# A change to a kernel

A Trainium2 kernel in raw Bass. Each change is traced through the code before it is run; then its result is given, and at the end why.

## The inputs

From the reference program:

~~~python
kernel_name = 'mk_dlrm_tower_d1_rec_r8_e5a876'
~~~

The reference program's inputs, by name, type and shape:

~~~text
dense_ctx: float32 [512, 16]
ids: int32 [512, 40]
tbl_0: float32 [1000, 16]
tbl_1: float32 [12500, 16]
tbl_2: float32 [125000, 16]
tbl_3: float32 [125000, 16]
tbl_4: float32 [1250, 16]
tbl_5: float32 [125000, 16]
tbl_6: float32 [12500, 16]
tbl_7: float32 [1000, 16]
tbl_8: float32 [125000, 16]
tbl_9: float32 [12500, 16]
tbl_10: float32 [1000, 16]
tbl_11: float32 [12500, 16]
tbl_12: float32 [125000, 16]
tbl_13: float32 [12500, 16]
tbl_14: float32 [1000, 16]
tbl_15: float32 [1250, 16]
tbl_16: float32 [1250, 16]
tbl_17: float32 [1250, 16]
tbl_18: float32 [125000, 16]
tbl_19: float32 [1250, 16]
tbl_20: float32 [12500, 16]
tbl_21: float32 [1000, 16]
tbl_22: float32 [12500, 16]
tbl_23: float32 [12500, 16]
tbl_24: float32 [1250, 16]
tbl_25: float32 [125000, 16]
tbl_26: float32 [12500, 16]
tbl_27: float32 [125000, 16]
tbl_28: float32 [12500, 16]
tbl_29: float32 [125000, 16]
tbl_30: float32 [1000, 16]
tbl_31: float32 [1000, 16]
tbl_32: float32 [1250, 16]
tbl_33: float32 [1250, 16]
tbl_34: float32 [1000, 16]
tbl_35: float32 [125000, 16]
tbl_36: float32 [125000, 16]
tbl_37: float32 [1250, 16]
tbl_38: float32 [1250, 16]
tbl_39: float32 [125000, 16]
W_top1: float32 [400, 512]
b_top1: float32 [512]
W_top2: float32 [512, 256]
b_top2: float32 [256]
W_top3: float32 [256, 1]
L0_rec_k0: float32 [128, 40, 40]
L0_rec_k1: float32 [128, 128, 40]
L0_rec_k2: float32 [128, 128, 40]
~~~

## The kernel

This version passes the check below. Parts that the changes do not touch are left out, as marked.

~~~python
from contextlib import ExitStack
import concourse.bass as bass
from concourse import mybir
B, M, D, H = 512, 40, 16, 128
P = 128
BT = B // P
DG = 4
GROUPS = D // DG
COLS = DG * P
SH = 3
LOW = 64
ROWS = SH * M
NPAIR = (M // 2 + 1) // SH
MB = COLS // H
NB = M // MB
NE = NB // 2
KB = P // D
NK = D
GW = KB * M + KB
F1, F2 = 512, 256
ND = 16
O1, O2 = F1 // P, F2 // P
MACS = NE * MB
# ... lines 24 to 26 left out
ALU = mybir.AluOpType
ACT = mybir.ActivationFunctionType
AX = mybir.AxisListType
def build(nc, ids, tables, dense_t, k0a, k0b, k1, k2, w1, w1d, b1, w2, b2, w3, ident_in, mask_in, select_in, out):
    with ExitStack() as ctx:
        def sb(name, shape, dt=F32):
            return ctx.enter_context(nc.sbuf_tensor(name, shape, dt))
        def sem(name):
            return ctx.enter_context(nc.semaphore(name))
# ... lines 36 to 38 left out
        k1_hi = sb("k1_hi", [H, M * H], F32R)
        k1_lo = sb("k1_lo", [H, M * H], F32R)
# ... lines 41 to 44 left out
        b1_sb = sb("b1_sb", [P, O1])
        b2_sb = sb("b2_sb", [P, O2])
        ident = sb("ident", [P, P])
        mask = sb("mask", [P, KB])
        idx = sb("idx", [P, M], I32)
        emb_raw = sb("emb_raw", [P, M * D])
# ... lines 51 to 64 left out
        scaled = sb("scaled", [P, 2, NE * COLS])
        sums = sb("sums", [P, 2, 2 * MB, H])
# ... lines 67 to 70 left out
        scratch = nc.dram_tensor("x2_scratch", [P, D * H], F32, kind="Internal").ap()
        h1_sb = x2_g[:, 0:F1].rearrange("p (o b) -> p o b", o=O1)
        h2_sb = x2_g[:, F1:F1 + F2].rearrange("p (o b) -> p o b", o=O2)
# ... lines 74 to 82 left out
        ps = [ctx.enter_context(nc.psum_tensor(n, [P, COLS], F32))
              for n in ("ps_yd0", "ps_yd1", "ps_ya0", "ps_ya1", "ps_s0", "ps_s1", "ps_x1", "ps_tail")]
        ps_yd, ps_ya, ps_s, ps_x1, ps_tail = ps[0:2], ps[2:4], ps[4:6], ps[6], ps[7]
        idx_in = sem("idx_in")
# ... lines 87 to 89 left out
        gathered = sem("gathered")
# ... lines 91 to 97 left out
        emb_ready = sem("emb_ready")
        scal_ready = sem("scal_ready")
# ... lines 100 to 112 left out
        yd_full = sem("yd_full")
        ya_full = sem("ya_full")
        mac_done = sem("mac_done")
        scaled_ready = sem("scaled_ready")
        pool_added = sem("pool_added")
        x2_ready = sem("x2_ready")
# ... lines 119 to 125 left out
        z0_ready = sem("z0_ready")
# ... lines 127 to 130 left out
        h1_full = sem("h1_full")
        h1_ready = sem("h1_ready")
        h2_full = sem("h2_full")
        h2_ready = sem("h2_ready")
# ... lines 135 to 142 left out
        def scalar_of(m, d):
            return emb_sc[:, m * D + d:m * D + d + 1]
# ... lines 145 to 147 left out
        def _(sp):
            sp.dma_start(idx[:], ids[0:P, :]).then_inc(idx_in, 16)
            for dst, src in ((ident, ident_in), (mask, mask_in)):
                sp.dma_start(dst[:], src).then_inc(small_in, 16)
            for dst, src in ((pairs, k0a), (pairs_b, k0b), (select_stage, select_in)):
                sp.dma_start(dst, src).then_inc(small_in, 16)
            sp.dma_start(k1_stage, k1).then_inc(k1_in, 16)
            for dst, src in ((k2_sb, k2), (w1_sb, w1), (w2_sb, w2), (w3_sb, w3),
                             (b1_sb, b1), (b2_sb, b2)):
                sp.dma_start(dst[:], src).then_inc(late_in, 16)
            sp.dma_start(w1d_sb, w1d).then_inc(late_in, 16)
            def store_x2(bt, dq):
                g = bt * GROUPS + dq
                sp.wait_ge(x2_ready, (g + 1) * DG)
                sp.nop(nofuse=True)
                if dq == 0:
                    sp.wait_ge(x2g_in, bt * 16)
                    sp.nop(nofuse=True)
                sl = slice(dq * DG * H, (dq + 1) * DG * H)
# ... lines 167 to 192 left out
            def iteration(bt, tail):
                if tail:
                    store_x2(bt - 1, GROUPS - 1)
                    load_x2_g(bt - 1)
                store_x2(bt, 0)
                store_x2(bt, 1)
                lay_blocks(bt)
                store_x2(bt, 2)
                if tail:
                    store_y(bt - 1)
# ... lines 203 to 209 left out
        def _(pe):
            def x0_columns(L, t, dq):
                if dq == 0:
                    pe.wait_ge(emb_ready, t + 1)
                pe.wait_ge(prod_ready, L * NPAIR)
                pe.nop(nofuse=True)
                for i in range(DG):
                    ins = pe.transpose(ps_s[0][0:M, i * P:(i + 1) * P], emb_v[:, :, dq * DG + i], ident[:])
                ins.then_inc(x0_full, 1)
            def first_fields(L):
                pe.wait_ge(x0l_ready, L + 1)
                pe.matmul(ps_s[0][0:ROWS, :], select[:, 0:ROWS], x0_split[:],
                          start=True, stop=True).then_inc(rep_full, 1)
            def second_fields(L, t):
                if t == 1:
                    pe.wait_ge(rep_ready, L + 1)
                elif t > 1:
                    pe.wait_ge(prod_ready, L * NPAIR + t - 1)
                pe.matmul(ps_s[(t + 1) % 2][0:ROWS, :], select[:, (t + 1) * ROWS:(t + 2) * ROWS], x0_split[:],
                          start=True, stop=True).then_inc(shift_full, 1)
            def pair_matmul(L, t):
                if t == 0:
                    pe.wait_ge(x1_ready, L)
                pe.wait_ge(prodl_ready, L * NPAIR + t + 1)
                ks = slice(t * H, (t + 1) * H)
                pe.matmul(ps_x1[:], pairs_hi[:, ks], prod_hi[:, t % 2, :], start=(t == 0), stop=False)
                pe.matmul(ps_x1[:], pairs_lo[:, ks], prod_hi[:, t % 2, :], start=False, stop=False)
                pe.matmul(ps_x1[:], pairs_hi[:, ks], prod_lo[:, t % 2, :],
                          start=False, stop=(t == NPAIR - 1)).then_inc(pair_mm, 1)
            def bank(g, j, n):
                q = NB * j + n
                e = q // 2
                side, full, read = ((ps_yd, yd_full, mac_done), (ps_ya, ya_full, scaled_ready))[q % 2]
                if n == 0:
                    pe.wait_ge(x1l_ready, g * DG + j + 1)
                if not (isinstance(g, int) and g == 0 and e < 2):
                    done = g * (DG * NE) + e - 1
                    pe.wait_ge(read, done * MB if q % 2 == 0 else done)
                y = side[e % 2]
                hi, lo = x1_hi[:, j * P:(j + 1) * P], x1_lo[:, j * P:(j + 1) * P]
                ks = slice(n * COLS, (n + 1) * COLS)
                pe.matmul(y[:], hi, k1_hi[:, ks], start=True, stop=False)
                pe.matmul(y[:], hi, k1_lo[:, ks], start=False, stop=False)
                ins = pe.matmul(y[:], lo, k1_hi[:, ks], start=False, stop=True)
                ins.then_inc(full, 1)
            def gram_block(t, k, banks=(ps_tail,)):
                if k == 0:
                    pe.wait_ge(x0g_ready, 2 * (t + 1))
                    pe.wait_ge(x2g_in, 16 * (t + 1))
                    pe.wait_ge(blocks_in, 16 * KB * (t + 1))
                elif k >= len(banks):
                    pe.wait_ge(gram_ready, t * NK + k - len(banks) + 1)
                pe.matmul(banks[k % len(banks)][:, 0:GW], x2_g[:, k * H:(k + 1) * H], blocks[:, k, :],
                          start=True, stop=True).then_inc(gram_full, 1)
            def x0_blocks(bt, half):
                if half == 0:
                    pe.wait_ge(x0h_ready, (bt + 1) * GROUPS)
                    pe.nop(nofuse=True)
                    pe.wait_ge(gram_ready, bt * NK)
                    pe.nop(nofuse=True)
                else:
                    pe.wait_ge(x0g_ready, 2 * bt + 1)
                    pe.nop(nofuse=True)
                for i in range(NK // 2):
                    k = half * (NK // 2) + i
                    ins = pe.transpose(ps_tail[:, i * M:(i + 1) * M], x0_t[:, k * P:(k + 1) * P],
                                       ident[0:M, 0:M])
                ins.then_inc(x0g_full, 1)
            def layer2(t, m0, m1, last=False):
                if m0 == 0:
                    pe.wait_ge(gram_ready, (t + 1) * NK)
                    if not last:
                        pe.wait_ge(x0g_ready, 2 * (t + 2))
                for m in range(m0, m1):
                    ins = pe.matmul(ps_tail[:, 0:P].rearrange("o (k b) -> o k b", k=NK), k2_sb[:, m * H:(m + 1) * H],
                                    gram_v[:, :, :, m], start=(m == 0), stop=(m == M - 1))
                if m1 == M:
                    ins.then_inc(z2_full, 1)
# ... lines 288 to 301 left out
            def mlp2(t, o):
                if o == 0:
                    pe.wait_ge(h1_ready, t + 1)
                for i in range(O1):
                    ins = pe.matmul(ps_tail[:, o * P:(o + 1) * P], w2_sb[:, i, o * P:(o + 1) * P],
                                    h1_sb[:, i, :], start=(i == 0), stop=(i == O1 - 1))
                if o == O2 - 1:
                    ins.then_inc(h2_full, 1)
            def mlp3(t):
                pe.wait_ge(h2_ready, t + 1)
                for i in range(O2):
                    ins = pe.matmul(ps_tail[0:1, 0:P], w3_sb[:, i:i + 1], h2_sb[:, i, :],
                                    start=(i == 0), stop=(i == O2 - 1))
                ins.then_inc(y_full, 1)
            def iteration(bt, tail, more):
                for dq in range(GROUPS):
                    g = bt * GROUPS + dq
                    L = g + 1
                    ahead = more or dq < GROUPS - 1
                    for j in range(DG):
                        for n in range(NB):
                            q = NB * j + n
                            bank(g, j, n)
                            if ahead and q == 0:
                                first_fields(L)
                            if ahead and q % 4 == 1 and q < 4 * NPAIR:
                                second_fields(L, q // 4)
                            if ahead and q % 4 == 3 and 1 <= q // 4 <= NPAIR:
                                pair_matmul(L, q // 4 - 1)
                            if q == 33 and (more or dq < GROUPS - 2):
                                x0_columns(L + 1, bt + (dq + 2) // GROUPS, (dq + 2) % GROUPS)
                            if tail and dq == 1 and q % 2 == 1 and 3 <= q < 3 + 2 * NK:
                                gram_block(bt - 1, (q - 3) // 2)
                            if dq == 2 and q in (4, 8):
                                x0_blocks(bt, q // 4 - 1)
                            if tail and dq == 2 and 12 <= q < 32:
                                layer2(bt - 1, (q - 12) * M // 20, (q - 11) * M // 20)
                            if tail and dq == 3 and q in (5, 7, 9, 11):
                                mlp1(bt - 1, (q - 5) // 2)
                            if tail and dq == 3 and q in (17, 19):
                                mlp2(bt - 1, (q - 17) // 2)
                            if tail and dq == 3 and q == 25:
                                mlp3(bt - 1)
# ... lines 345 to 371 left out
        def _(dve):
            def macs(g, dq, j, e):
                dve.wait_ge(yd_full, g * (DG * NE) + j * NE + e + 1)
                y = ps_yd[(j * NE + e) % 2]
                for i in range(MB):
                    m = 2 * e * MB + i
                    acc = sums[:, j % 2, i, :]
                    yi = y[:, i * H:(i + 1) * H]
                    s = scalar_of(m, dq * DG + j)
                    if e == 0:
                        ins = dve.tensor_scalar(acc, yi, s, None, ALU.mult)
                    else:
                        dve.wait_ge(mac_done, g * (DG * MACS) + j * MACS + (e - 1) * MB + i + 1)
                        ins = dve.scalar_tensor_tensor(out=acc, in0=yi, scalar=s, in1=acc, op0=ALU.mult, op1=ALU.add)
                    ins.then_inc(mac_done, 1)
            def reduce_x2(g, dq, j):
                tile = g * DG + j
                dve.wait_ge(mac_done, (tile + 1) * MACS)
                dve.wait_ge(pool_added, (tile + 1) * (NE - 1))
                if dq == GROUPS - 1:
                    dve.wait_ge(x2_stored, g * 16)
                elif not (isinstance(g, int) and g < GROUPS):
                    dve.wait_ge(x2_stored, (g - GROUPS + 1) * 16)
                d = dq * DG + j
                dve.tensor_reduce(x2_t[:, d * H:(d + 1) * H], sums[:, j % 2].rearrange("p s o -> p o s"),
                                  AX.X, ALU.add).then_inc(x2_ready, 1)
            def product(L, t):
                dve.wait_ge(shift_full, L * NPAIR + t + 1)
                if t == 0:
                    dve.wait_ge(rep_ready, L + 1)
                if t < 2:
                    dve.wait_ge(prodl_ready, L * NPAIR)
                else:
                    dve.wait_ge(prodl_ready, L * NPAIR + t - 1)
                dve.tensor_tensor(prod[:, t % 2, :], ps_s[(t + 1) % 2][0:ROWS, :], x0_rep[:],
                                  ALU.mult).then_inc(prod_ready, 1)
            def product_low(L, t):
                n = L * NPAIR + t
                dve.wait_ge(prodh_ready, n + 1)
                dve.tensor_tensor(prod_lo[:, t % 2, :], prod[:, t % 2, :], prod_hi[:, t % 2, :].bitcast(F32),
                                  ALU.subtract).then_inc(prodl_ready, 1)
            def x0_low(L):
                dve.wait_ge(x0h_ready, L + 1)
                dve.tensor_tensor(x0_split[LOW:LOW + M, :], ps_s[0][0:M, :], x0_split[0:M, :].bitcast(F32),
                                  ALU.subtract).then_inc(x0l_ready, 1)
            def x1_low(L, j0, j1):
                dve.wait_ge(x1h_ready, L * DG + j1)
                cs = slice(j0 * P, j1 * P)
                dve.tensor_tensor(x1_lo[:, cs], x1_sb[:, cs], x1_hi[:, cs].bitcast(F32),
                                  ALU.subtract).then_inc(x1l_ready, j1 - j0)
            def z0_sum(L, dq):
                dve.wait_ge(x1_ready, L + 1)
                dve.tensor_reduce(z0_part[:, dq, :], x1_sb[:].rearrange("h (d b) -> h b d", d=DG),
                                  AX.X, ALU.add).then_inc(z0_parts, 1)
            def z0_total(t):
                dve.wait_ge(h1_full, t)
                dve.wait_ge(z0_parts, (t + 1) * GROUPS)
                dve.tensor_reduce(z0_sb[:], z0_part[:].rearrange("h q b -> h b q"), AX.X,
                                  ALU.add).then_inc(z0_ready, 1)
            def iteration(bt, more):
                for dq in range(GROUPS):
                    g = bt * GROUPS + dq
                    L, dq1 = g + 1, (dq + 1) % GROUPS
                    ahead = more or dq < GROUPS - 1
                    dve.wait_ge(scal_ready, g + 1)
                    for j in range(DG):
                        for e in range(NE):
                            a = j * NE + e
                            macs(g, dq, j, e)
                            if a == 1:
                                x1_low(g, DG - 1, DG)
                            if ahead and a % 2 == 1 and a < 2 * NPAIR:
                                product(L, a // 2)
                            if ahead and a % 2 == 0 and 1 <= a // 2 <= NPAIR:
                                product_low(L, a // 2 - 1)
                            if e == 1 and j > 0:
                                reduce_x2(g, dq, j - 1)
                            if e == 1 and j == 0 and not (isinstance(g, int) and g == 0):
                                reduce_x2(g - 1, (dq - 1) % GROUPS, DG - 1)
                            if a == 16 and dq == GROUPS - 1:
                                z0_total(bt)
                            if a == 17 and ahead:
                                if dq1 == 0:
                                    dve.wait_ge(z0_ready, bt + 1)
                                z0_sum(L, dq1)
                                x1_low(L, 0, DG - 1)
                            if a == 18 and (more or dq < GROUPS - 2):
                                x0_low(L + 1)
            dve.memset(x0_split[:].bitcast(F32), 0.0).then_inc(split_zeroed, 1)
            dve.memset(blocks[:], 0.0).then_inc(blocks_zeroed, 1)
            dve.wait_ge(small_in, 16 * 5)
            dve.tensor_tensor(pairs, pairs, pairs_b, ALU.add).then_inc(pairs_ready, 1)
            dve.wait_ge(blocks_zeroed, 1)
            dve.tensor_copy(blocks[:, :, KB * M:GW], mask[:].unsqueeze(1).to_broadcast([P, NK, KB])).then_inc(blocks_init, 1)
            dve.wait_ge(k1h_ready, 1)
            dve.tensor_tensor(k1_lo[:], k1_stage, k1_hi[:].bitcast(F32), ALU.subtract).then_inc(k1l_ready, 1)
            dve.wait_ge(halves_ready, 2)
            dve.tensor_tensor(pairs_lo[:], pairs, pairs_hi[:].bitcast(F32), ALU.subtract).then_inc(halves_ready, 1)
# ... lines 470 to 484 left out
        def _(act):
            def scale_bank(g, dq, j, a):
                e = a - j * NE
                tile = g * DG + j
                act.wait_ge(ya_full, g * (DG * NE) + a + 1)
                if not (isinstance(g, int) and g * DG + j < 2):
                    act.wait_ge(pool_added, (tile - 1) * (NE - 1))
                y = ps_ya[a % 2]
                for i in range(MB):
                    m = (2 * e + 1) * MB + i
                    at = e * COLS + i * H
                    ins = act.activation(scaled[:, j % 2, at:at + H], y[:, i * H:(i + 1) * H], ACT.Copy,
                                         scale=scalar_of(m, dq * DG + j))
                ins.then_inc(scaled_ready, 1)
            def x0_out(L, t, dq):
                act.wait_ge(x0_full, L + 1)
                act.wait_ge(shift_full, L * NPAIR)
                act.activation(x0_split[0:M, :], ps_s[0][0:M, :], ACT.Copy)
                if dq == 0:
                    act.wait_ge(x0g_full, 2 * t)
                act.activation(x0t_v[:, dq * DG:(dq + 1) * DG, :],
                               ps_s[0][0:M, :].rearrange("m (d b) -> m d b", d=DG), ACT.Copy).then_inc(x0h_ready, 1)
            def replicas_out(L):
                act.wait_ge(rep_full, L + 1)
                act.wait_ge(prod_ready, L * NPAIR)
                act.activation(x0_rep[:], ps_s[0][0:ROWS, :], ACT.Copy).then_inc(rep_ready, 1)
            def product_high(L, t):
                n = L * NPAIR + t
                act.wait_ge(prod_ready, n + 1)
                if t < 2:
                    act.wait_ge(pair_mm, L * NPAIR)
                else:
                    act.wait_ge(pair_mm, n - 1)
                act.activation(prod_hi[:, t % 2, :], prod[:, t % 2, :], ACT.Copy).then_inc(prodh_ready, 1)
            def x1_out(L):
                act.wait_ge(pair_mm, (L + 1) * NPAIR)
                act.wait_ge(z0_parts, L)
                act.wait_ge(x1l_ready, L * DG)
                act.activation(x1_sb[:], ps_x1[:], ACT.Copy).then_inc(x1_ready, 1)
            def x1_high(L, j0, j1):
                act.wait_ge(x1_ready, L + 1)
                if not (isinstance(L, int) and L == 0):
                    act.wait_ge(ya_full, (L - 1) * (DG * NE) + j1 * NE)
                cs = slice(j0 * P, j1 * P)
                act.activation(x1_hi[:, cs], x1_sb[:, cs], ACT.Copy).then_inc(x1h_ready, j1 - j0)
            def take_embeddings(t):
                act.wait_ge(gathered, (t + 1) * M * 16)
                act.wait_ge(x0_full, t * GROUPS)
                act.wait_ge(scal_ready, t * GROUPS)
                act.activation(emb[:], emb_raw[:], ACT.Copy).then_inc(emb_ready, 1)
            def take_scalars(t, dq):
                act.wait_ge(emb_ready, t + 1)
                if not (isinstance(t, int) and t == 0):
                    act.wait_ge(mac_done, ((t - 1) * GROUPS + dq + 1) * DG * MACS)
                ds = slice(dq * DG, (dq + 1) * DG)
                act.activation(sc_v[:, :, ds], emb_v[:, 0:M, ds], ACT.Copy).then_inc(scal_ready, 1)
            def x0g_out(bt, half):
                act.wait_ge(x0g_full, 2 * bt + half + 1)
                act.wait_ge(blocks_in, 16 * KB * bt)
                w = NK // 2 * M
                act.activation(x0_g[:, half * w:(half + 1) * w], ps_tail[:, 0:w], ACT.Copy).then_inc(x0g_ready, 1)
            def gram_out(t, k, banks=(ps_tail,)):
                act.wait_ge(gram_full, t * NK + k + 1)
                act.activation(gram[:, k, :], banks[k % len(banks)][:, 0:GW], ACT.Copy).then_inc(gram_ready, 1)
            def z2_out(t):
                act.wait_ge(z2_full, t + 1)
                act.activation(z2_sb, ps_tail[:, 0:P], ACT.Copy).then_inc(z2_ready, 1)
            def relu(t, full, ready, dst, bias, n):
                act.wait_ge(full, t + 1)
                for o in range(n):
                    ins = act.activation(dst[:, o, :], ps_tail[:, o * P:(o + 1) * P], ACT.Relu, bias=bias[:, o:o + 1])
                ins.then_inc(ready, 1)
            def y_out(t):
                act.wait_ge(y_full, t + 1)
                act.activation(y_sb, ps_tail[0:1, 0:P], ACT.Copy).then_inc(y_ready, 1)
            def iteration(bt, tail, more):
                for dq in range(GROUPS):
                    g = bt * GROUPS + dq
                    L, dq1 = g + 1, (dq + 1) % GROUPS
                    ahead = more or dq < GROUPS - 1
                    if dq == 0 and more:
                        act.dma_start(idx[:], ids[bass.ds((bt + 1) * P, P), :]).then_inc(idx_in, 16)
                    for j in range(DG):
                        for e in range(NE):
                            a = j * NE + e
                            if a == 0:
                                act.wait_ge(scal_ready, g + 1)
                            scale_bank(g, dq, j, a)
                            if a == 0:
                                x1_high(g, DG - 1, DG)
                            if a == 0 and ahead:
                                replicas_out(L)
                            if ahead and a % 2 == 1 and a < 2 * NPAIR:
                                product_high(L, a // 2)
                            if a == 14 and dq == 2 and more:
                                take_embeddings(bt + 1)
                            if a == 6 and dq == 3 and more:
                                for s in range(3):
                                    take_scalars(bt + 1, s)
                            if a == 6 and dq == 0:
                                if tail:
                                    take_scalars(bt, 3)
                            if tail and dq == 1 and 1 <= a < 1 + NK:
                                gram_out(bt - 1, a - 1)
                            if dq == 2 and a in (2, 4):
                                x0g_out(bt, a // 2 - 1)
                            if tail and dq == 2 and a == 16:
                                z2_out(bt - 1)
                            if tail and dq == 3 and a == 6:
                                relu(bt - 1, h1_full, h1_ready, h1_sb, b1_sb, O1)
                            if tail and dq == 3 and a == 10:
                                relu(bt - 1, h2_full, h2_ready, h2_sb, b2_sb, O2)
                            if tail and dq == 3 and a == 13:
                                y_out(bt - 1)
                            if a == 16 and ahead:
                                x1_out(L)
                                x1_high(L, 0, DG - 1)
                            if a == 17 and (more or dq < GROUPS - 2):
                                x0_out(L + 1, bt + (dq + 2) // GROUPS, (dq + 2) % GROUPS)
            act.wait_ge(small_in, 16 * 5)
            act.activation(select[:], select_stage, ACT.Copy).then_inc(halves_ready, 1)
            act.wait_ge(pairs_ready, 1)
            act.activation(pairs_hi[:], pairs, ACT.Copy).then_inc(halves_ready, 1)
            act.wait_ge(k1_in, 16)
            act.activation(k1_hi[:], k1_stage, ACT.Copy).then_inc(k1h_ready, 1)
            take_embeddings(0)
            for s in range(GROUPS):
# ... lines 612 to 634 left out
        def _(pool):
            def gather(t, f):
                if f == 0:
                    pool.wait_ge(idx_in, 16 * (t + 1))
                    pool.nop(nofuse=True)
                    pool.wait_ge(emb_ready, t)
                    pool.nop(nofuse=True)
                pool.indirect_dma_start(emb_raw[:, f * D:(f + 1) * D], None, tables[f],
                                        bass.IndirectOffsetOnAxis(ap=idx[:, f:f + 1], axis=0)).then_inc(gathered, 16)
            def iteration(bt, more):
                for dq in range(GROUPS):
                    g = bt * GROUPS + dq
                    for j in range(DG):
                        tile = g * DG + j
                        dst = sums[:, j % 2, MB:2 * MB, :].rearrange("p s o -> p (s o)")
                        for e in range(1, NE):
                            pool.wait_ge(scaled_ready, g * (DG * NE) + j * NE + e + 1)
                            src = scaled[:, j % 2, e * COLS:(e + 1) * COLS]
                            if e == 1:
                                if not (isinstance(g, int) and g * DG + j < 2):
                                    pool.wait_ge(x2_ready, tile - 1)
                                other = scaled[:, j % 2, 0:COLS]
                            else:
                                pool.wait_ge(pool_added, tile * (NE - 1) + e - 1)
                                other = dst
                            pool.tensor_tensor(dst, src, other, ALU.add).then_inc(pool_added, 1)
                            slot = j * (NE - 1) + e - 1
                            f = dq * 15 + slot - 1
                            if more and dq < 3 and 1 <= slot and f < min(M, 15 * (dq + 1)):
                                gather(bt + 1, f)
            for f in range(M):
                gather(0, f)
            iteration(0, True)
            with pool.Fori(1, BT - 1) as bt:
                iteration(bt, True)
            iteration(BT - 1, False)
def select_rows(np):
    i, j = np.tile(np.arange(M), SH), np.repeat(np.arange(SH), M)
    fields = np.concatenate([(i - NPAIR * j) % M] + [(i + t) % M for t in range(NPAIR)])
    out = np.zeros((LOW + M, fields.size), np.float32)
    for at in (0, LOW):
        out[at + fields, np.arange(fields.size)] = 1.0
    return out
def kernel(**inputs):
# ... lines 679 to 683 left out
    i, j = np.tile(np.arange(M), SH), np.repeat(np.arange(SH), M)
# ... lines 685 to 708 left out
    tables = {f"tbl_{f}": a[f"tbl_{f}"] for f in range(M)}
    nc = bacc.Bacc("TRN2", target_bir_lowering=False, num_devices=1)
    def dram(name, array):
        return nc.dram_tensor(name, array.shape, mybir.dt.from_np(array.dtype), kind="ExternalInput").ap()
    args = {name: dram(name, array) for name, array in arrays.items()}
    tabs = [dram(name, array) for name, array in tables.items()]
    out = nc.dram_tensor("out", [B, 1], F32, kind="ExternalOutput").ap()
    build(nc, tables=tabs, out=out, **args)
# ... lines 717 to 719 left out
~~~

## The check

Each version is built for the chip and then run in the instruction-level simulator with its race detector on. The run must end, and the outputs must be finite and agree with the reference within bounds. A version can fail by a data race, a semaphore race, a deadlock, NaN or inf, wrong values, a read of memory that it has not written, or a refusal by the build. The simulator fills memory that was never written with NaN and refuses most reads of bytes that still belong to an earlier tile. The race detector takes semaphore waits and drains, with what follows from them, as order. Queue order serves between TensorE's matmuls and transposes, except in the row-tile case below; on another engine it does not order a compute instruction's write after an earlier compute instruction's read, whatever the distance. It also counts as data races, when nothing orders them, two engines on one PSUM bank and 32-partition quadrant, reads included; two matmuls from different row tiles of one tiling mode into one bank and quadrant; and two Pool instructions in which different Q7 cores both read or both write the same 16 partitions, the cores being counted from each operand's start partition. A wait on an engine's compute instruction covers its earlier compute instructions. Most reads of SBUF or PSUM bytes last written under another tensor's name are refused, padding included.

## Change 1, to the kernel above

~~~diff
--- before.py
+++ after.py
@@ -13,14 +13,22 @@
 NPAIR = (M // 2 + 1) // SH
 MB = COLS // H
 NB = M // MB
-NE = NB // 2
+NQ = DG * NB
+READERS = ("VSVSVSVSVS", "VSVSSVSVSS")
+OWNER = "".join(READERS[j % 2] for j in range(DG))
+RANK = [OWNER[:q].count(OWNER[q]) for q in range(NQ)]
+V_AT = [OWNER[:NB * j].count("V") for j in range(DG + 1)]
+S_AT = [OWNER[:NB * j].count("S") for j in range(DG + 1)]
+ADD_AT = [S_AT[j] - j for j in range(DG + 1)]
+NV, NS, NADD = V_AT[DG], S_AT[DG], ADD_AT[DG]
+MAXADD = max(ADD_AT[j + 1] - ADD_AT[j] for j in range(DG))
+NG = M // GROUPS
 KB = P // D
 NK = D
 GW = KB * M + KB
 F1, F2 = 512, 256
 ND = 16
 O1, O2 = F1 // P, F2 // P
-MACS = NE * MB
 F32 = mybir.dt.float32
 F32R = mybir.dt.float32r
 I32 = mybir.dt.int32
@@ -62,7 +70,7 @@
         x1_lo = sb("x1_lo", [H, COLS], F32R)
         z0_part = sb("z0_part", [H, GROUPS, P])
         z0_sb = sb("z0_sb", [H, P])
-        scaled = sb("scaled", [P, 2, NE * COLS])
+        scaled = sb("scaled", [P, 2, MAXADD * COLS])
         sums = sb("sums", [P, 2, 2 * MB, H])
         x2_t = sb("x2_t", [P, D * H])
         x2_g = sb("x2_g", [P, NK * H])
@@ -81,8 +89,8 @@
         pairs = x2_t[0:ROWS, (NPAIR + 1) * ROWS:(NPAIR + 1) * ROWS + NPAIR * H]
         k1_stage = scaled[:].rearrange("p a c -> p (a c)")
         ps = [ctx.enter_context(nc.psum_tensor(n, [P, COLS], F32))
-              for n in ("ps_yd0", "ps_yd1", "ps_ya0", "ps_ya1", "ps_s0", "ps_s1", "ps_x1", "ps_tail")]
-        ps_yd, ps_ya, ps_s, ps_x1, ps_tail = ps[0:2], ps[2:4], ps[4:6], ps[6], ps[7]
+              for n in ("ps_yv0", "ps_yv1", "ps_ys0", "ps_ys1", "ps_s0", "ps_s1", "ps_x1", "ps_tail")]
+        ps_yv, ps_ys, ps_s, ps_x1, ps_tail = ps[0:2], ps[2:4], ps[4:6], ps[6], ps[7]
         idx_in = sem("idx_in")
         small_in = sem("small_in")
         k1_in = sem("k1_in")
@@ -110,8 +118,8 @@
         x1_ready = sem("x1_ready")
         x1h_ready = sem("x1h_ready")
         x1l_ready = sem("x1l_ready")
-        yd_full = sem("yd_full")
-        ya_full = sem("ya_full")
+        yv_full = sem("yv_full")
+        ys_full = sem("ys_full")
         mac_done = sem("mac_done")
         scaled_ready = sem("scaled_ready")
         pool_added = sem("pool_added")
@@ -146,7 +154,6 @@
         block = ctx.enter_context(nc.Block())
         @block.sync
         def _(sp):
-            sp.dma_start(idx[:], ids[0:P, :]).then_inc(idx_in, 16)
             for dst, src in ((ident, ident_in), (mask, mask_in)):
                 sp.dma_start(dst[:], src).then_inc(small_in, 16)
             for dst, src in ((pairs, k0a), (pairs_b, k0b), (select_stage, select_in)):
@@ -236,22 +243,21 @@
                 pe.matmul(ps_x1[:], pairs_lo[:, ks], prod_hi[:, t % 2, :], start=False, stop=False)
                 pe.matmul(ps_x1[:], pairs_hi[:, ks], prod_lo[:, t % 2, :],
                           start=False, stop=(t == NPAIR - 1)).then_inc(pair_mm, 1)
-            def bank(g, j, n):
-                q = NB * j + n
-                e = q // 2
-                side, full, read = ((ps_yd, yd_full, mac_done), (ps_ya, ya_full, scaled_ready))[q % 2]
+            def bank(g, q):
+                j, n, e = q // NB, q % NB, RANK[q]
                 if n == 0:
                     pe.wait_ge(x1l_ready, g * DG + j + 1)
                 if not (isinstance(g, int) and g == 0 and e < 2):
-                    done = g * (DG * NE) + e - 1
-                    pe.wait_ge(read, done * MB if q % 2 == 0 else done)
-                y = side[e % 2]
+                    if OWNER[q] == "V":
+                        pe.wait_ge(mac_done, (g * NV + e - 1) * MB)
+                    else:
+                        pe.wait_ge(scaled_ready, g * NS + e - 1)
+                y, full = (ps_yv, yv_full) if OWNER[q] == "V" else (ps_ys, ys_full)
                 hi, lo = x1_hi[:, j * P:(j + 1) * P], x1_lo[:, j * P:(j + 1) * P]
                 ks = slice(n * COLS, (n + 1) * COLS)
-                pe.matmul(y[:], hi, k1_hi[:, ks], start=True, stop=False)
-                pe.matmul(y[:], hi, k1_lo[:, ks], start=False, stop=False)
-                ins = pe.matmul(y[:], lo, k1_hi[:, ks], start=False, stop=True)
-                ins.then_inc(full, 1)
+                pe.matmul(y[e % 2][:], hi, k1_hi[:, ks], start=True, stop=False)
+                pe.matmul(y[e % 2][:], hi, k1_lo[:, ks], start=False, stop=False)
+                pe.matmul(y[e % 2][:], lo, k1_hi[:, ks], start=False, stop=True).then_inc(full, 1)
             def gram_block(t, k, banks=(ps_tail,)):
                 if k == 0:
                     pe.wait_ge(x0g_ready, 2 * (t + 1))
@@ -318,30 +324,28 @@
                     g = bt * GROUPS + dq
                     L = g + 1
                     ahead = more or dq < GROUPS - 1
-                    for j in range(DG):
-                        for n in range(NB):
-                            q = NB * j + n
-                            bank(g, j, n)
-                            if ahead and q == 0:
-                                first_fields(L)
-                            if ahead and q % 4 == 1 and q < 4 * NPAIR:
-                                second_fields(L, q // 4)
-                            if ahead and q % 4 == 3 and 1 <= q // 4 <= NPAIR:
-                                pair_matmul(L, q // 4 - 1)
-                            if q == 33 and (more or dq < GROUPS - 2):
-                                x0_columns(L + 1, bt + (dq + 2) // GROUPS, (dq + 2) % GROUPS)
-                            if tail and dq == 1 and q % 2 == 1 and 3 <= q < 3 + 2 * NK:
-                                gram_block(bt - 1, (q - 3) // 2)
-                            if dq == 2 and q in (4, 8):
-                                x0_blocks(bt, q // 4 - 1)
-                            if tail and dq == 2 and 12 <= q < 32:
-                                layer2(bt - 1, (q - 12) * M // 20, (q - 11) * M // 20)
-                            if tail and dq == 3 and q in (5, 7, 9, 11):
-                                mlp1(bt - 1, (q - 5) // 2)
-                            if tail and dq == 3 and q in (17, 19):
-                                mlp2(bt - 1, (q - 17) // 2)
-                            if tail and dq == 3 and q == 25:
-                                mlp3(bt - 1)
+                    for q in range(NQ):
+                        bank(g, q)
+                        if ahead and q == 0:
+                            first_fields(L)
+                        if ahead and q % 4 == 1 and q < 4 * NPAIR:
+                            second_fields(L, q // 4)
+                        if ahead and q % 4 == 3 and 1 <= q // 4 <= NPAIR:
+                            pair_matmul(L, q // 4 - 1)
+                        if q == 33 and (more or dq < GROUPS - 2):
+                            x0_columns(L + 1, bt + (dq + 2) // GROUPS, (dq + 2) % GROUPS)
+                        if tail and dq == 1 and q % 2 == 1 and 3 <= q < 3 + 2 * NK:
+                            gram_block(bt - 1, (q - 3) // 2)
+                        if dq == 2 and q in (4, 8):
+                            x0_blocks(bt, q // 4 - 1)
+                        if tail and dq == 2 and 12 <= q < 32:
+                            layer2(bt - 1, (q - 12) * M // 20, (q - 11) * M // 20)
+                        if tail and dq == 3 and q in (5, 7, 9, 11):
+                            mlp1(bt - 1, (q - 5) // 2)
+                        if tail and dq == 3 and q in (17, 19):
+                            mlp2(bt - 1, (q - 17) // 2)
+                        if tail and dq == 3 and q == 25:
+                            mlp3(bt - 1)
             pe.wait_ge(small_in, 16 * 5)
             x0_columns(0, 0, 0)
             pe.wait_ge(halves_ready, 3)
@@ -370,24 +374,22 @@
             mlp3(t)
         @block.vector
         def _(dve):
-            def macs(g, dq, j, e):
-                dve.wait_ge(yd_full, g * (DG * NE) + j * NE + e + 1)
-                y = ps_yd[(j * NE + e) % 2]
+            def macs(g, dq, q):
+                j, n, e = q // NB, q % NB, RANK[q]
+                dve.wait_ge(yv_full, g * NV + e + 1)
                 for i in range(MB):
-                    m = 2 * e * MB + i
                     acc = sums[:, j % 2, i, :]
-                    yi = y[:, i * H:(i + 1) * H]
-                    s = scalar_of(m, dq * DG + j)
-                    if e == 0:
-                        ins = dve.tensor_scalar(acc, yi, s, None, ALU.mult)
+                    y = ps_yv[e % 2][:, i * H:(i + 1) * H]
+                    s = scalar_of(n * MB + i, dq * DG + j)
+                    if e == V_AT[j]:
+                        ins = dve.tensor_scalar(acc, y, s, None, ALU.mult)
                     else:
-                        dve.wait_ge(mac_done, g * (DG * MACS) + j * MACS + (e - 1) * MB + i + 1)
-                        ins = dve.scalar_tensor_tensor(out=acc, in0=yi, scalar=s, in1=acc, op0=ALU.mult, op1=ALU.add)
+                        dve.wait_ge(mac_done, (g * NV + e - 1) * MB + i + 1)
+                        ins = dve.scalar_tensor_tensor(out=acc, in0=y, scalar=s, in1=acc, op0=ALU.mult, op1=ALU.add)
                     ins.then_inc(mac_done, 1)
             def reduce_x2(g, dq, j):
-                tile = g * DG + j
-                dve.wait_ge(mac_done, (tile + 1) * MACS)
-                dve.wait_ge(pool_added, (tile + 1) * (NE - 1))
+                dve.wait_ge(mac_done, (g * NV + V_AT[j + 1]) * MB)
+                dve.wait_ge(pool_added, g * NADD + ADD_AT[j + 1])
                 if dq == GROUPS - 1:
                     dve.wait_ge(x2_stored, g * 16)
                 elif not (isinstance(g, int) and g < GROUPS):
@@ -434,29 +436,31 @@
                     L, dq1 = g + 1, (dq + 1) % GROUPS
                     ahead = more or dq < GROUPS - 1
                     dve.wait_ge(scal_ready, g + 1)
-                    for j in range(DG):
-                        for e in range(NE):
-                            a = j * NE + e
-                            macs(g, dq, j, e)
-                            if a == 1:
-                                x1_low(g, DG - 1, DG)
-                            if ahead and a % 2 == 1 and a < 2 * NPAIR:
-                                product(L, a // 2)
-                            if ahead and a % 2 == 0 and 1 <= a // 2 <= NPAIR:
-                                product_low(L, a // 2 - 1)
-                            if e == 1 and j > 0:
-                                reduce_x2(g, dq, j - 1)
-                            if e == 1 and j == 0 and not (isinstance(g, int) and g == 0):
-                                reduce_x2(g - 1, (dq - 1) % GROUPS, DG - 1)
-                            if a == 16 and dq == GROUPS - 1:
-                                z0_total(bt)
-                            if a == 17 and ahead:
-                                if dq1 == 0:
-                                    dve.wait_ge(z0_ready, bt + 1)
-                                z0_sum(L, dq1)
-                                x1_low(L, 0, DG - 1)
-                            if a == 18 and (more or dq < GROUPS - 2):
-                                x0_low(L + 1)
+                    for q in range(NQ):
+                        if OWNER[q] == "V":
+                            macs(g, dq, q)
+                        if q % 2:
+                            continue
+                        a = q // 2
+                        if a == 1:
+                            x1_low(g, DG - 1, DG)
+                        if ahead and a % 2 == 1 and a < 2 * NPAIR:
+                            product(L, a // 2)
+                        if ahead and a % 2 == 0 and 1 <= a // 2 <= NPAIR:
+                            product_low(L, a // 2 - 1)
+                        if q % NB == 2 and q > NB:
+                            reduce_x2(g, dq, q // NB - 1)
+                        if q == 2 and not (isinstance(g, int) and g == 0):
+                            reduce_x2(g - 1, (dq - 1) % GROUPS, DG - 1)
+                        if a == 16 and dq == GROUPS - 1:
+                            z0_total(bt)
+                        if a == 17 and ahead:
+                            if dq1 == 0:
+                                dve.wait_ge(z0_ready, bt + 1)
+                            z0_sum(L, dq1)
+                            x1_low(L, 0, DG - 1)
+                        if a == 18 and (more or dq < GROUPS - 2):
+                            x0_low(L + 1)
             dve.memset(x0_split[:].bitcast(F32), 0.0).then_inc(split_zeroed, 1)
             dve.memset(blocks[:], 0.0).then_inc(blocks_zeroed, 1)
             dve.wait_ge(small_in, 16 * 5)
@@ -483,18 +487,24 @@
             reduce_x2(BT * GROUPS - 1, GROUPS - 1, DG - 1)
         @block.scalar
         def _(act):
-            def scale_bank(g, dq, j, a):
-                e = a - j * NE
-                tile = g * DG + j
-                act.wait_ge(ya_full, g * (DG * NE) + a + 1)
-                if not (isinstance(g, int) and g * DG + j < 2):
-                    act.wait_ge(pool_added, (tile - 1) * (NE - 1))
-                y = ps_ya[a % 2]
+            def scale_bank(g, dq, q):
+                j, n, e = q // NB, q % NB, RANK[q]
+                act.wait_ge(ys_full, g * NS + e + 1)
+                first = e == S_AT[j]
+                if first:
+                    dst = sums[:, j % 2, MB:2 * MB, :].rearrange("p s o -> p (s o)")
+                else:
+                    dst = scaled[:, j % 2, (e - S_AT[j] - 1) * COLS:(e - S_AT[j]) * COLS]
+                if not (isinstance(g, int) and g == 0 and j < 2):
+                    if first:
+                        act.wait_ge(x2_ready, g * DG + j - 1)
+                    elif j < 2:
+                        act.wait_ge(pool_added, (g - 1) * NADD + ADD_AT[j + DG - 1])
+                    else:
+                        act.wait_ge(pool_added, g * NADD + ADD_AT[j - 1])
                 for i in range(MB):
-                    m = (2 * e + 1) * MB + i
-                    at = e * COLS + i * H
-                    ins = act.activation(scaled[:, j % 2, at:at + H], y[:, i * H:(i + 1) * H], ACT.Copy,
-                                         scale=scalar_of(m, dq * DG + j))
+                    ins = act.activation(dst[:, i * H:(i + 1) * H], ps_ys[e % 2][:, i * H:(i + 1) * H], ACT.Copy,
+                                         scale=scalar_of(n * MB + i, dq * DG + j))
                 ins.then_inc(scaled_ready, 1)
             def x0_out(L, t, dq):
                 act.wait_ge(x0_full, L + 1)
@@ -524,7 +534,7 @@
             def x1_high(L, j0, j1):
                 act.wait_ge(x1_ready, L + 1)
                 if not (isinstance(L, int) and L == 0):
-                    act.wait_ge(ya_full, (L - 1) * (DG * NE) + j1 * NE)
+                    act.wait_ge(ys_full, (L - 1) * NS + S_AT[j1])
                 cs = slice(j0 * P, j1 * P)
                 act.activation(x1_hi[:, cs], x1_sb[:, cs], ACT.Copy).then_inc(x1h_ready, j1 - j0)
             def take_embeddings(t):
@@ -535,7 +545,7 @@
             def take_scalars(t, dq):
                 act.wait_ge(emb_ready, t + 1)
                 if not (isinstance(t, int) and t == 0):
-                    act.wait_ge(mac_done, ((t - 1) * GROUPS + dq + 1) * DG * MACS)
+                    act.wait_ge(mac_done, ((t - 1) * GROUPS + dq + 1) * NV * MB)
                 ds = slice(dq * DG, (dq + 1) * DG)
                 act.activation(sc_v[:, :, ds], emb_v[:, 0:M, ds], ACT.Copy).then_inc(scal_ready, 1)
             def x0g_out(bt, half):
@@ -562,45 +572,44 @@
                     g = bt * GROUPS + dq
                     L, dq1 = g + 1, (dq + 1) % GROUPS
                     ahead = more or dq < GROUPS - 1
-                    if dq == 0 and more:
-                        act.dma_start(idx[:], ids[bass.ds((bt + 1) * P, P), :]).then_inc(idx_in, 16)
-                    for j in range(DG):
-                        for e in range(NE):
-                            a = j * NE + e
-                            if a == 0:
-                                act.wait_ge(scal_ready, g + 1)
-                            scale_bank(g, dq, j, a)
-                            if a == 0:
-                                x1_high(g, DG - 1, DG)
-                            if a == 0 and ahead:
-                                replicas_out(L)
-                            if ahead and a % 2 == 1 and a < 2 * NPAIR:
-                                product_high(L, a // 2)
-                            if a == 14 and dq == 2 and more:
-                                take_embeddings(bt + 1)
-                            if a == 6 and dq == 3 and more:
-                                for s in range(3):
-                                    take_scalars(bt + 1, s)
-                            if a == 6 and dq == 0:
-                                if tail:
-                                    take_scalars(bt, 3)
-                            if tail and dq == 1 and 1 <= a < 1 + NK:
-                                gram_out(bt - 1, a - 1)
-                            if dq == 2 and a in (2, 4):
-                                x0g_out(bt, a // 2 - 1)
-                            if tail and dq == 2 and a == 16:
-                                z2_out(bt - 1)
-                            if tail and dq == 3 and a == 6:
-                                relu(bt - 1, h1_full, h1_ready, h1_sb, b1_sb, O1)
-                            if tail and dq == 3 and a == 10:
-                                relu(bt - 1, h2_full, h2_ready, h2_sb, b2_sb, O2)
-                            if tail and dq == 3 and a == 13:
-                                y_out(bt - 1)
-                            if a == 16 and ahead:
-                                x1_out(L)
-                                x1_high(L, 0, DG - 1)
-                            if a == 17 and (more or dq < GROUPS - 2):
-                                x0_out(L + 1, bt + (dq + 2) // GROUPS, (dq + 2) % GROUPS)
+                    act.wait_ge(scal_ready, g + 1)
+                    for q in range(NQ):
+                        if OWNER[q] == "S":
+                            scale_bank(g, dq, q)
+                        if q % 2 == 0:
+                            continue
+                        a = q // 2
+                        if a == 0:
+                            x1_high(g, DG - 1, DG)
+                        if a == 0 and ahead:
+                            replicas_out(L)
+                        if ahead and a % 2 == 1 and a < 2 * NPAIR:
+                            product_high(L, a // 2)
+                        if a == 14 and dq == 2 and more:
+                            take_embeddings(bt + 1)
+                        if a == 6 and dq == 3 and more:
+                            for s in range(3):
+                                take_scalars(bt + 1, s)
+                        if a == 6 and dq == 0:
+                            if tail:
+                                take_scalars(bt, 3)
+                        if tail and dq == 1 and 1 <= a < 1 + NK:
+                            gram_out(bt - 1, a - 1)
+                        if dq == 2 and a in (2, 4):
+                            x0g_out(bt, a // 2 - 1)
+                        if tail and dq == 2 and a == 16:
+                            z2_out(bt - 1)
+                        if tail and dq == 3 and a == 6:
+                            relu(bt - 1, h1_full, h1_ready, h1_sb, b1_sb, O1)
+                        if tail and dq == 3 and a == 10:
+                            relu(bt - 1, h2_full, h2_ready, h2_sb, b2_sb, O2)
+                        if tail and dq == 3 and a == 13:
+                            y_out(bt - 1)
+                        if a == 16 and ahead:
+                            x1_out(L)
+                            x1_high(L, 0, DG - 1)
+                        if a == 17 and (more or dq < GROUPS - 2):
+                            x0_out(L + 1, bt + (dq + 2) // GROUPS, (dq + 2) % GROUPS)
             act.wait_ge(small_in, 16 * 5)
             act.activation(select[:], select_stage, ACT.Copy).then_inc(halves_ready, 1)
             act.wait_ge(pairs_ready, 1)
@@ -633,41 +642,53 @@
             y_out(t)
         @block.gpsimd
         def _(pool):
-            def gather(t, f):
-                if f == 0:
-                    pool.wait_ge(idx_in, 16 * (t + 1))
-                    pool.nop(nofuse=True)
-                    pool.wait_ge(emb_ready, t)
-                    pool.nop(nofuse=True)
-                pool.indirect_dma_start(emb_raw[:, f * D:(f + 1) * D], None, tables[f],
-                                        bass.IndirectOffsetOnAxis(ap=idx[:, f:f + 1], axis=0)).then_inc(gathered, 16)
-            def iteration(bt, more):
-                for dq in range(GROUPS):
-                    g = bt * GROUPS + dq
-                    for j in range(DG):
-                        tile = g * DG + j
-                        dst = sums[:, j % 2, MB:2 * MB, :].rearrange("p s o -> p (s o)")
-                        for e in range(1, NE):
-                            pool.wait_ge(scaled_ready, g * (DG * NE) + j * NE + e + 1)
-                            src = scaled[:, j % 2, e * COLS:(e + 1) * COLS]
-                            if e == 1:
-                                if not (isinstance(g, int) and g * DG + j < 2):
-                                    pool.wait_ge(x2_ready, tile - 1)
-                                other = scaled[:, j % 2, 0:COLS]
-                            else:
-                                pool.wait_ge(pool_added, tile * (NE - 1) + e - 1)
-                                other = dst
-                            pool.tensor_tensor(dst, src, other, ALU.add).then_inc(pool_added, 1)
-                            slot = j * (NE - 1) + e - 1
-                            f = dq * 15 + slot - 1
-                            if more and dq < 3 and 1 <= slot and f < min(M, 15 * (dq + 1)):
-                                gather(bt + 1, f)
-            for f in range(M):
-                gather(0, f)
-            iteration(0, True)
-            with pool.Fori(1, BT - 1) as bt:
-                iteration(bt, True)
-            iteration(BT - 1, False)
+            def gathers(t, f0, f1):
+                for f in range(f0, f1):
+                    pool.indirect_dma_start(emb_raw[:, f * D:(f + 1) * D], None, tables[f],
+                                            bass.IndirectOffsetOnAxis(ap=idx[:, f:f + 1], axis=0)).then_inc(gathered, 16)
+            def load_idx(t):
+                pool.wait_ge(gathered, t * M * 16)
+                pool.nop(nofuse=True)
+                pool.dma_start(idx[:], ids[bass.ds(t * P, P), :]).then_inc(idx_in, 16)
+            def may_gather(t):
+                pool.wait_ge(idx_in, 16 * (t + 1))
+                pool.nop(nofuse=True)
+                pool.wait_ge(emb_ready, t)
+                pool.nop(nofuse=True)
+            def group(bt, dq, fetch):
+                g = bt * GROUPS + dq
+                far = dq == GROUPS - 1
+                if fetch and far:
+                    load_idx(bt + 2)
+                for j in range(DG):
+                    dst = sums[:, j % 2, MB:2 * MB, :].rearrange("p s o -> p (s o)")
+                    for e in range(1, S_AT[j + 1] - S_AT[j]):
+                        slot = ADD_AT[j] + e - 1
+                        pool.wait_ge(scaled_ready, g * NS + S_AT[j] + e + 1)
+                        if e > 1:
+                            pool.wait_ge(pool_added, g * NADD + slot)
+                        pool.tensor_tensor(dst, dst, scaled[:, j % 2, (e - 1) * COLS:e * COLS],
+                                           ALU.add).then_inc(pool_added, 1)
+                        if fetch and far and slot == 5:
+                            may_gather(bt + 2)
+                        if fetch and 6 <= slot < 6 + NG:
+                            f = slot - 6 if far else (dq + 1) * NG + slot - 6
+                            gathers(bt + 2 if far else bt + 1, f, f + 1)
+            pool.dma_start(idx[:], ids[0:P, :]).then_inc(idx_in, 16)
+            pool.wait_ge(idx_in, 16)
+            gathers(0, 0, M)
+            load_idx(1)
+            may_gather(1)
+            gathers(1, 0, NG)
+            for dq in range(GROUPS - 1):
+                group(0, dq, True)
+            with pool.Fori(0, BT - 2) as bt:
+                group(bt, GROUPS - 1, True)
+                for dq in range(GROUPS - 1):
+                    group(bt + 1, dq, True)
+            group(BT - 2, GROUPS - 1, False)
+            for dq in range(GROUPS):
+                group(BT - 1, dq, False)
 def select_rows(np):
     i, j = np.tile(np.arange(M), SH), np.repeat(np.arange(SH), M)
     fields = np.concatenate([(i - NPAIR * j) % M] + [(i + t) % M for t in range(NPAIR)])
~~~

### Trace

1. Hunks in order.
- Constants: NE=5 per tile and MACS go; NQ, READERS, OWNER, RANK, V_AT, S_AT, ADD_AT, NV, NS, NADD, MAXADD, NG arrive.
- `scaled` shrinks from NE*COLS to MAXADD*COLS per slot; `k1_stage` is a view of it.
- PSUM tensors and semaphores are renamed yv/ys.
- The sync queue loses the first `idx` load.
- PE `bank` indexes by q and RANK.
- DVE `macs` and `reduce_x2` use the new counts; the loop is flat over q.
- ACT `scale_bank` writes its first bank of a tile into `sums`; its `idx` load goes; `x1_high` and `take_scalars` use new counts.
- Pool: idx loads, gathers and adds are rearranged.

2. Constants. M=40, H=128, COLS=4*128=512, MB=4, NB=10, old NE=5, NQ=40. "VSVSVSVSVS" has 5 V and 5 S; "VSVSSVSVSS" has V at 0,2,5,7 (4 V) and S at 1,3,4,6,8,9 (6 S). V_AT=[0,5,9,14,18], S_AT=[0,5,11,16,22], ADD_AT=[0,4,9,13,18]. NV=18, NS=22, NADD=18, MAXADD=5, NG=10. The comprehensions stand at module level, where READERS, OWNER and NB are visible. 18 and 22 are both even, so RANK%2 is the same parity in every group.

3. Space. MAXADD=5 equals the old NE=5, so `scaled` is still 2*5*512=5120 columns. `k1_stage` needs M*H=5120 columns: it fits exactly.

4. PE `bank`. The e-th V bank of group g goes to ps_yv[e%2] and waits mac_done >= (g*18+e-1)*4: bank g*18+e-2 holds that slot, and (index+1)*4 is the wait value. S: scaled_ready >= g*22+e-1 is likewise the bank two back. The exemption `g==0 and e<2` is right. For e=0, g=1: (18-1)*4=68, the bank of rank 16 done, parity 0. Closed.

5. DVE `macs`. e==V_AT[j] starts a tile with tensor_scalar into sums[:, j%2, i]. Otherwise mac_done >= (g*18+e-1)*4+i+1, which is the write of the same acc by the previous V bank. The first write at tile j follows the read by `reduce_x2` of tile j-2, same engine. Does a wait order this write after that read? PE waited x1l_ready before bank q=10j, but that names x1 halves. `reduce_x2(j-1)` runs at q%10==2 of tile j, so `reduce_x2(j-2)` ran at q=2 of tile j-1 on DVE, incrementing x2_ready to g*4+j-1. The tensor_scalar of tile j sits after it. In tile j-1, macs at q=4 or later increment mac_done after that reduce on the DVE queue, and the check says that a wait on an engine's compute instruction covers its earlier compute instructions. The accumulate waits of tile j-1's later banks wait on mac_done values of those macs: tile 1's bank at q=17 (rank 8) waits the bank of rank 7 at q=15, which follows the reduce at q=12. Tile 0's and 2's bank at q+8 waits q+6. Closed by the line `dve.wait_ge(mac_done, (g * NV + e - 1) * MB + i + 1)`.

6. Reduce waits. mac_done >= (g*18+V_AT[j+1])*4 and pool_added >= g*18+ADD_AT[j+1]. For j=3: g*18+18. When called with g-1, j=3, this is g*18. The S half of sums is written first by ACT, then by Pool adds; each tile has 4 or 5 adds, so pool_added covers the last add and through its scaled_ready wait the ACT write. Closed.

7. ACT `scale_bank`. First bank: sums upper half, slot j%2; waits x2_ready >= g*4+j-1, meaning the reduce of tile index g*4+j-2 is finished. That is the last reader; Pool's adds into that half precede that reduce through pool_added. Others: scaled[:, j%2, (e-S_AT[j]-1)*512 ...], at most index 4 in tiles 1 and 3, fits. Wait for j<2: (g-1)*18+ADD_AT[j+3]: j=0 gives ADD_AT[3]=13, the adds of tile 2 of the prior group; j=1 gives ADD_AT[4]=18, tile 3. For j>=2: ADD_AT[j-1], adds through tile j-2. All match the slot's last readers. In group 0, j<2, `scaled` still holds k1_stage: ACT reads it for k1_hi, DVE for k1_lo. PE's bank needs k1_lo; ys_full therefore follows if PE waited k1l_ready, a line left out but untouched in kind.

8. Does the new ACT wait on x2_ready make a deadlock? ACT at tile j's first bank (q=10j+1) waits the reduce of tile j-2, which DVE issues at q=10(j-1)+2. That DVE step needs Pool's adds of tile j-2 (ACT's S banks of tile j-2, already issued) and mac_done. Before it, DVE at tile j-1's q=0 needs PE. PE is ahead only by two banks a side. ACT at q=10j+1 has passed tile j-1. DVE up to q=10(j-1)+2 needs ACT only to matching earlier positions (`product_low` needs product_high from an earlier a). The x2_stored wait in reduce for dq==3 needs the SP store. No cycle.

9. Side work timing. DVE's duties now run at even q after macs(q) if owned; ACT's at odd q. V owners at tile 1: q=10,12,15,17; S at 11,13,14,16,18,19. Duty at a falls on q=2a for DVE and q=2a+1 for ACT, the same places as the old a. PE inserts at q unchanged. Check buffer hazards that used bank order: `x1_high` waits ys_full >= (L-1)*22+S_AT[j1], the last S bank of tile j1-1 of the previous group. The last bank of each tile, n=9, is S in both patterns, so PE matmuls on x1_hi up to there are all covered. x1_low writes x1_lo after x1h_ready, thus after ACT's wait. Closed.

10. `take_scalars` in iteration bt+1, s<3 at a=6 (q=13), dq=3: waits mac_done >= (bt*4+s+1)*72, so DVE has finished group s of tile bt. ACT's own scale reads of those columns: queue order does not order a write after an earlier read, but ACT's earlier scale_banks are implied by scaled_ready → PE → mac_done? For group s of bt, DVE is at the end of group s; for s=2, the end of group 2 only. ACT's last scale read there is bank q=39 of group 2, rank 21. ACT itself then at group 3 waits ys_full of rank 0 on (q=4 in tile 0 is V; ranks 0..4 at q=1,3,5,7,9). Bank (g=3, e=1) by PE waits scaled_ready >= 3*22+0=66, which is rank 21 of group 2. ACT waited ys_full for e=1 by q=3, before q=13. Closed. `take_scalars(bt,3)` at dq==0, q=13 likewise, with mac_done at the end of group 3.

11. ACT `take_scalars` for t with emb_ready: `scal_ready, g+1` wait is now at the start of the group, same position as a==0.
`take_embeddings(bt+1)` stays at a=14, dq=2: waits gathered >= (bt+2)*640. It writes emb after x0_full and scal_ready >= (bt+1)*4.

12. Pool gathers. Fori(0, BT-2) with BT=4: bt=0,1. Prologue: idx for tile 0, wait, gathers(0, 0..39). load_idx(1) waits gathered >= 640. may_gather(1): idx_in >= 32, emb_ready >= 1, then gathers(1,0..9). group(0,0..2): f=(dq+1)*10+slot-6 for slots 6..15 gives 10..39 of tile 1. Loop bt=0: group(0,3): load_idx(2) waits gathered >= 2*640; slot 5 may_gather(2): idx_in >= 48, emb_ready >= 2; gathers tile 2 f=0..9. Then group(1,0..2) tile 2's 10..39. bt=1: tile 3. After: group(2,3,False), group(3,0..3,False). Every group 0..15 appears once.

13. Is there a block? take_embeddings(1) at ACT group 2 q=29 needs all 40 gathers of tile 1, issued by Pool at slot 15 of group 2. Slots: tile 0 4 adds (0..3), tile 1 slots 4..8, tile 2 slots 9..12, tile 3 slots 13..17. Slot 15 is tile 3, e=3: it waits scaled_ready >= g*22+16+3+1=g*22+20, the S bank of rank 19. Tile 3 starts at q=30; S at 31,33,34,36,38,39 with ranks 16..21. Rank 19 is q=36. ACT's take_embeddings stands at a=14, q=29, before scale_bank q=31..36 on the same ACT queue.

14. Test of step 13. ACT at group 2, q=29: `act.wait_ge(gathered, (t + 1) * M * 16)` with t=1 needs 1280. Pool's gathers in group 2: f=30+slot-6, so f=39 at slot 15. Pool at slot 13 needs scaled_ready >= g*22+18, rank 17 at q=33, which ACT has not done. Slots 6..12 give f=30..36; f=37,38,39 come only at slots 13..15. Only 37 gathers of tile 1 can finish, 77*16=1232 < 1280. ACT waits on Pool, Pool on ACT. But the first trip's ACT code must carry this placement: `if a == 14 and dq == 2 and more: take_embeddings(bt + 1)` is printed in `iteration`, and the iteration(0,...) call lies in left-out lines of the scalar block; with four tiles and a fetch of the next one, more is true there.

15. Recheck of the slot position. In the old code f=dq*15+slot-1, dq=2: f=39 at slot 10; the old slots had 4 per tile, slot 10 in tile 2, e=3, waiting scaled_ready of a=13, just before a=14: consistent with the old pass. In the new code slot 10 gives f=34. The gate does not move, while the gathers moved later by five slots. The cycle stands.

16. Other places. `pool.dma_start(idx)` overwrites after gathered shows all readers done. Pool add: dst and in0 identical, SBUF operands at partition 0, legal; consecutive adds wait on pool_added, and for e==1 the prior dst is another slot. idx_in and gathered increments stay ordered by their full-count waits at tile changes.

17. Weighing. The stop in group 2 of the first batch tile is met on every schedule: ACT at q=29 needs 1280 and Pool can bring 1232 before ACT's bank at q=33. No earlier data race was found in the groups before it. The forecast is that the run stops with ACT and Pool waiting on each other.

Verdict before the run: it deadlocks (chance of passing: 4 in 100).

### Result

The version deadlocked.

~~~text
DeadlockException: Deadlock detected!
simulate(): machine quiescent with 7 timeline(s) still parked — deadlock:
  Core 0: ACT waits for PL, PL waits for ACT.
  The program has branches, so an instruction said to be still to come may never run.
  Core 0: ACT is stuck at I-7668 (EventSemaphore, just before kernel.py:544): gathered (Sem104) is 1232 and must be >= 1280. PL I-10196 (DMACopy, kernel.py:647) would add 16, but comes 2 instructions after I-10193, where PL is stuck; 42 more instructions would add to it.
  Core 0: PL is stuck at I-10193 (TensorTensor, kernel.py:670): scaled_ready (Sem130) is 60 and must be >= 62. ACT I-7675 (Activation, kernel.py:506) would add 1, but comes 6 instructions after I-7668, where ACT is stuck; 203 more instructions would add to it.
  Core 0: PE is stuck at I-895 (EventSemaphore, just before kernel.py:224): emb_ready (Sem112) is 1 and must be >= 2. ACT I-7669 (Activation, kernel.py:544) would add 1, but comes 1 instruction after I-7668, where ACT is stuck; 1 more instruction would add to it.
  Core 0: DVE is stuck at I-4435 (TensorReduce, kernel.py:426): x1_ready (Sem124) is 3 and must be >= 4. ACT I-7685 (Activation, kernel.py:533) would add 1, but comes 13 instructions after I-7668, where ACT is stuck; 8 more instructions would add to it.
  Core 0: SP is stuck at I-91 (EventSemaphore, just before kernel.py:174): x2_ready (Sem132) is 11 and must be >= 12. DVE I-4481 (TensorReduce, kernel.py:398) would add 1, but comes 28 instructions after I-4435, where DVE is stuck; 36 more instructions would add to it.
~~~

## Trying a fix

Step 14 found this fault. The 1232 against 1280 is the ACT wait in `take_embeddings(1)`, and the 60 against 62 is the Pool add at slot 13 of group 2. With `take_embeddings` left at q=29, a repair must issue f=39 by slot 12, the last slot fed by ACT's bank q=29; delaying ACT alone fails, since PE at q=33 waits `emb_ready`.

~~~diff
--- before.py
+++ after.py
@@ -670,8 +670,8 @@
                         pool.tensor_tensor(dst, dst, scaled[:, j % 2, (e - 1) * COLS:e * COLS],
                                            ALU.add).then_inc(pool_added, 1)
-                        if fetch and far and slot == 5:
+                        if fetch and far and slot == 2:
                             may_gather(bt + 2)
-                        if fetch and 6 <= slot < 6 + NG:
-                            f = slot - 6 if far else (dq + 1) * NG + slot - 6
+                        if fetch and 3 <= slot < 3 + NG:
+                            f = slot - 3 if far else (dq + 1) * NG + slot - 3
                             gathers(bt + 2 if far else bt + 1, f, f + 1)
             pool.dma_start(idx[:], ids[0:P, :]).then_inc(idx_in, 16)
~~~

Slots 3 to 12 still bring ten fields per group. Slot 12 of group 2 waits for 44+16=60, the count ACT reaches by `scale_bank` at q=29, before `take_embeddings`, so `gathered` can reach 1280. In group 3 `may_gather` moves to slot 2; its index load and `emb_ready` need nothing later from ACT. Index and count totals stay unchanged. The remaining risk is a race or wrong value in later groups that the early stop hid. Chance of passing: 84 in 100.

The patched version passed the check.

The run confirms that ending the gathers at slot 12 removes the deadlock and that no race or wrong value was hidden behind it; the patched version was not run on a chip. The patch cures the fault and gives up no part of the change. In group 3 fewer adds, three instead of six, stand between `load_idx` and `may_gather`. The two moves, of `may_gather` and of the gathers, were tested only together.

## Why change 1 failed

The deciding rule comes from the code and the message: a semaphore wait holds its engine's stream, so an instruction behind it cannot supply what the wait needs. Before the change, f=39 came at slot 10 and needed only the bank of a=13, which ACT scales before `take_embeddings`. The Trainium skill's page "Debugging Trainium Hangs" lists unsatisfiable semaphore waits as a cause, so a chip would hang too.

The trace in hindsight. The forecast before the first run was right, and steps 13 and 14 decided it. Step 15's comparison with the old kernel also recounts correctly. Two side remarks are false, and neither bears on the verdict: step 1 says that `scaled` shrinks, though MAXADD equals the old NE and step 3 finds the same 5120 columns, and step 10 puts the calls for s<3 in iteration bt+1, though `take_scalars(bt + 1, s)` stands in iteration bt, to which the step's wait values belong. Step 7 rested on a left-out `k1l_ready` wait, and step 14 on the left-out first call of ACT's `iteration`; the message settles the second, since ACT is parked on that wait. The patched version, which keeps the other waits, passed, so the checker found no fault in the orders of steps 5 to 10.

To carry over. When side work is re-timed by a slot count on one engine, find its last issue and the compute wait before it, and check that the consumer's full-count wait on the other engine does not stand ahead of what that slot needs.
